# Pacing of the early embedding-row gathers on the GpSimd queue, and the start of the MLP weight loads

A Trainium2 kernel in raw Bass, reviewed for correctness before it was run.

## The reference

~~~python
import numpy as np
import jax
import jax.numpy as jnp
def _softmax(x, axis=-1):
    return jax.nn.softmax(x, axis=axis)
def _gelu(x):
    return jax.nn.gelu(x, approximate=True)
def _silu(x):
    return jax.nn.silu(x)
def _sigmoid(x):
    return jax.nn.sigmoid(x)
def _layernorm(x, axis=-1, eps=1e-05):
    m = jnp.mean(x, axis=axis, keepdims=True)
    v = jnp.var(x, axis=axis, keepdims=True)
    return (x - m) / jnp.sqrt(v + eps)
def _scatter_add(tgt, idx, src, axis=0):
    return tgt.at[idx].add(src)
def _segment_sum(src, seg, n):
    return jax.ops.segment_sum(src, seg, n)
kernel_name = 'mk_dlrm_tower_d1_rec_r8_b8f143'
def setup_inputs(seed: int=0):
    np.random.seed(seed)
    _w = jnp.asarray
    def _rec_inputs():
        import jax
        import jax.numpy as jnp
        _tk = jax.random.key(seed)
        dense_ctx = jax.random.normal(jax.random.fold_in(_tk, 190), (2048, 16), jnp.float32)
        ids = jnp.stack([jax.random.randint(jax.random.fold_in(_tk, 200 + f), (2048,), 0, v, jnp.int32) for f, v in enumerate([1000, 125000, 12500, 12500, 1000, 1250, 1000, 1000, 12500, 1000, 1000, 1000, 1250, 125000, 1000, 1000, 125000, 1250, 125000, 1250, 1250, 125000, 125000, 12500, 1000, 12500, 1000, 125000, 1250, 1000, 1000, 1000, 1250, 1000, 1250, 1250, 1250, 1000, 12500])], axis=1)
        tbl_0 = 0.05 * jax.random.normal(jax.random.fold_in(_tk, 500 + 0), (1000, 32), jnp.float32)
        tbl_1 = 0.05 * jax.random.normal(jax.random.fold_in(_tk, 500 + 1), (125000, 32), jnp.float32)
        tbl_2 = 0.05 * jax.random.normal(jax.random.fold_in(_tk, 500 + 2), (12500, 32), jnp.float32)
        tbl_3 = 0.05 * jax.random.normal(jax.random.fold_in(_tk, 500 + 3), (12500, 32), jnp.float32)
        tbl_4 = 0.05 * jax.random.normal(jax.random.fold_in(_tk, 500 + 4), (1000, 32), jnp.float32)
        tbl_5 = 0.05 * jax.random.normal(jax.random.fold_in(_tk, 500 + 5), (1250, 32), jnp.float32)
        tbl_6 = 0.05 * jax.random.normal(jax.random.fold_in(_tk, 500 + 6), (1000, 32), jnp.float32)
        tbl_7 = 0.05 * jax.random.normal(jax.random.fold_in(_tk, 500 + 7), (1000, 32), jnp.float32)
        tbl_8 = 0.05 * jax.random.normal(jax.random.fold_in(_tk, 500 + 8), (12500, 32), jnp.float32)
        tbl_9 = 0.05 * jax.random.normal(jax.random.fold_in(_tk, 500 + 9), (1000, 32), jnp.float32)
        tbl_10 = 0.05 * jax.random.normal(jax.random.fold_in(_tk, 500 + 10), (1000, 32), jnp.float32)
        tbl_11 = 0.05 * jax.random.normal(jax.random.fold_in(_tk, 500 + 11), (1000, 32), jnp.float32)
        tbl_12 = 0.05 * jax.random.normal(jax.random.fold_in(_tk, 500 + 12), (1250, 32), jnp.float32)
        tbl_13 = 0.05 * jax.random.normal(jax.random.fold_in(_tk, 500 + 13), (125000, 32), jnp.float32)
        tbl_14 = 0.05 * jax.random.normal(jax.random.fold_in(_tk, 500 + 14), (1000, 32), jnp.float32)
        tbl_15 = 0.05 * jax.random.normal(jax.random.fold_in(_tk, 500 + 15), (1000, 32), jnp.float32)
        tbl_16 = 0.05 * jax.random.normal(jax.random.fold_in(_tk, 500 + 16), (125000, 32), jnp.float32)
        tbl_17 = 0.05 * jax.random.normal(jax.random.fold_in(_tk, 500 + 17), (1250, 32), jnp.float32)
        tbl_18 = 0.05 * jax.random.normal(jax.random.fold_in(_tk, 500 + 18), (125000, 32), jnp.float32)
        tbl_19 = 0.05 * jax.random.normal(jax.random.fold_in(_tk, 500 + 19), (1250, 32), jnp.float32)
        tbl_20 = 0.05 * jax.random.normal(jax.random.fold_in(_tk, 500 + 20), (1250, 32), jnp.float32)
        tbl_21 = 0.05 * jax.random.normal(jax.random.fold_in(_tk, 500 + 21), (125000, 32), jnp.float32)
        tbl_22 = 0.05 * jax.random.normal(jax.random.fold_in(_tk, 500 + 22), (125000, 32), jnp.float32)
        tbl_23 = 0.05 * jax.random.normal(jax.random.fold_in(_tk, 500 + 23), (12500, 32), jnp.float32)
        tbl_24 = 0.05 * jax.random.normal(jax.random.fold_in(_tk, 500 + 24), (1000, 32), jnp.float32)
        tbl_25 = 0.05 * jax.random.normal(jax.random.fold_in(_tk, 500 + 25), (12500, 32), jnp.float32)
        tbl_26 = 0.05 * jax.random.normal(jax.random.fold_in(_tk, 500 + 26), (1000, 32), jnp.float32)
        tbl_27 = 0.05 * jax.random.normal(jax.random.fold_in(_tk, 500 + 27), (125000, 32), jnp.float32)
        tbl_28 = 0.05 * jax.random.normal(jax.random.fold_in(_tk, 500 + 28), (1250, 32), jnp.float32)
        tbl_29 = 0.05 * jax.random.normal(jax.random.fold_in(_tk, 500 + 29), (1000, 32), jnp.float32)
        tbl_30 = 0.05 * jax.random.normal(jax.random.fold_in(_tk, 500 + 30), (1000, 32), jnp.float32)
        tbl_31 = 0.05 * jax.random.normal(jax.random.fold_in(_tk, 500 + 31), (1000, 32), jnp.float32)
        tbl_32 = 0.05 * jax.random.normal(jax.random.fold_in(_tk, 500 + 32), (1250, 32), jnp.float32)
        tbl_33 = 0.05 * jax.random.normal(jax.random.fold_in(_tk, 500 + 33), (1000, 32), jnp.float32)
        tbl_34 = 0.05 * jax.random.normal(jax.random.fold_in(_tk, 500 + 34), (1250, 32), jnp.float32)
        tbl_35 = 0.05 * jax.random.normal(jax.random.fold_in(_tk, 500 + 35), (1250, 32), jnp.float32)
        tbl_36 = 0.05 * jax.random.normal(jax.random.fold_in(_tk, 500 + 36), (1250, 32), jnp.float32)
        tbl_37 = 0.05 * jax.random.normal(jax.random.fold_in(_tk, 500 + 37), (1000, 32), jnp.float32)
        tbl_38 = 0.05 * jax.random.normal(jax.random.fold_in(_tk, 500 + 38), (12500, 32), jnp.float32)
        _rk = jax.random.fold_in(_tk, 7)
        W_top1 = 0.0363456 * jax.random.normal(jax.random.fold_in(_tk, 801), (757, 512), jnp.float32)
        W_top2 = 0.0441942 * jax.random.normal(jax.random.fold_in(_tk, 802), (512, 256), jnp.float32)
        W_top3 = 0.0625 * jax.random.normal(jax.random.fold_in(_tk, 803), (256, 1), jnp.float32)
        b_top1 = jnp.zeros((512,), jnp.float32)
        b_top2 = jnp.zeros((256,), jnp.float32)
        return (dense_ctx, ids, tbl_0, tbl_1, tbl_2, tbl_3, tbl_4, tbl_5, tbl_6, tbl_7, tbl_8, tbl_9, tbl_10, tbl_11, tbl_12, tbl_13, tbl_14, tbl_15, tbl_16, tbl_17, tbl_18, tbl_19, tbl_20, tbl_21, tbl_22, tbl_23, tbl_24, tbl_25, tbl_26, tbl_27, tbl_28, tbl_29, tbl_30, tbl_31, tbl_32, tbl_33, tbl_34, tbl_35, tbl_36, tbl_37, tbl_38, W_top1, b_top1, W_top2, b_top2, W_top3)
    dense_ctx, ids, tbl_0, tbl_1, tbl_2, tbl_3, tbl_4, tbl_5, tbl_6, tbl_7, tbl_8, tbl_9, tbl_10, tbl_11, tbl_12, tbl_13, tbl_14, tbl_15, tbl_16, tbl_17, tbl_18, tbl_19, tbl_20, tbl_21, tbl_22, tbl_23, tbl_24, tbl_25, tbl_26, tbl_27, tbl_28, tbl_29, tbl_30, tbl_31, tbl_32, tbl_33, tbl_34, tbl_35, tbl_36, tbl_37, tbl_38, W_top1, b_top1, W_top2, b_top2, W_top3 = _rec_inputs()
    def _L0_rec_setup():
        import jax, jax.numpy as jnp
        import numpy as np
        F = 39
        def _pair_indices(f):
            row, col = ([], [])
            for i in range(f - 1):
                for j in range(i + 1, f):
                    row.append(i)
                    col.append(j)
            return (np.array(row, np.int32), np.array(col, np.int32))
        ROW, COL = _pair_indices(F)
        key = jax.random.key(seed)
        k1, k2 = jax.random.split(key)
        B, k = (1024, 32)
        P = F * (F - 1) // 2
        inputs = jax.random.normal(k1, (B, F, k), dtype=jnp.float32)
        w = jax.random.normal(k2, (k, P, k), dtype=jnp.float32)
        return {'inputs': inputs, 'w': w}
    _L0_rec_all = _L0_rec_setup()
    _L0_rec_in = {k: v for k, v in _L0_rec_all.items() if k in ('w',)}
    del _L0_rec_all
    return {'dense_ctx': dense_ctx, 'ids': ids, 'tbl_0': tbl_0, 'tbl_1': tbl_1, 'tbl_2': tbl_2, 'tbl_3': tbl_3, 'tbl_4': tbl_4, 'tbl_5': tbl_5, 'tbl_6': tbl_6, 'tbl_7': tbl_7, 'tbl_8': tbl_8, 'tbl_9': tbl_9, 'tbl_10': tbl_10, 'tbl_11': tbl_11, 'tbl_12': tbl_12, 'tbl_13': tbl_13, 'tbl_14': tbl_14, 'tbl_15': tbl_15, 'tbl_16': tbl_16, 'tbl_17': tbl_17, 'tbl_18': tbl_18, 'tbl_19': tbl_19, 'tbl_20': tbl_20, 'tbl_21': tbl_21, 'tbl_22': tbl_22, 'tbl_23': tbl_23, 'tbl_24': tbl_24, 'tbl_25': tbl_25, 'tbl_26': tbl_26, 'tbl_27': tbl_27, 'tbl_28': tbl_28, 'tbl_29': tbl_29, 'tbl_30': tbl_30, 'tbl_31': tbl_31, 'tbl_32': tbl_32, 'tbl_33': tbl_33, 'tbl_34': tbl_34, 'tbl_35': tbl_35, 'tbl_36': tbl_36, 'tbl_37': tbl_37, 'tbl_38': tbl_38, 'W_top1': W_top1, 'b_top1': b_top1, 'W_top2': W_top2, 'b_top2': b_top2, 'W_top3': W_top3, 'L0_rec_w': _L0_rec_in['w']}
def reference(dense_ctx, ids, tbl_0, tbl_1, tbl_2, tbl_3, tbl_4, tbl_5, tbl_6, tbl_7, tbl_8, tbl_9, tbl_10, tbl_11, tbl_12, tbl_13, tbl_14, tbl_15, tbl_16, tbl_17, tbl_18, tbl_19, tbl_20, tbl_21, tbl_22, tbl_23, tbl_24, tbl_25, tbl_26, tbl_27, tbl_28, tbl_29, tbl_30, tbl_31, tbl_32, tbl_33, tbl_34, tbl_35, tbl_36, tbl_37, tbl_38, W_top1, b_top1, W_top2, b_top2, W_top3, L0_rec_w):
    import jax
    import jax.numpy as jnp
    def _L0_rec_ref(inputs, w):
        import jax, jax.numpy as jnp
        import numpy as np
        F = 39
        def _pair_indices(f):
            row, col = ([], [])
            for i in range(f - 1):
                for j in range(i + 1, f):
                    row.append(i)
                    col.append(j)
            return (np.array(row, np.int32), np.array(col, np.int32))
        ROW, COL = _pair_indices(F)
        p = inputs[:, ROW, :]
        q = inputs[:, COL, :]
        return jnp.einsum('bpc,apc,bpa->bp', p, w, q)
    e = jnp.stack([tbl_0[ids[:, 0]], tbl_1[ids[:, 1]], tbl_2[ids[:, 2]], tbl_3[ids[:, 3]], tbl_4[ids[:, 4]], tbl_5[ids[:, 5]], tbl_6[ids[:, 6]], tbl_7[ids[:, 7]], tbl_8[ids[:, 8]], tbl_9[ids[:, 9]], tbl_10[ids[:, 10]], tbl_11[ids[:, 11]], tbl_12[ids[:, 12]], tbl_13[ids[:, 13]], tbl_14[ids[:, 14]], tbl_15[ids[:, 15]], tbl_16[ids[:, 16]], tbl_17[ids[:, 17]], tbl_18[ids[:, 18]], tbl_19[ids[:, 19]], tbl_20[ids[:, 20]], tbl_21[ids[:, 21]], tbl_22[ids[:, 22]], tbl_23[ids[:, 23]], tbl_24[ids[:, 24]], tbl_25[ids[:, 25]], tbl_26[ids[:, 26]], tbl_27[ids[:, 27]], tbl_28[ids[:, 28]], tbl_29[ids[:, 29]], tbl_30[ids[:, 30]], tbl_31[ids[:, 31]], tbl_32[ids[:, 32]], tbl_33[ids[:, 33]], tbl_34[ids[:, 34]], tbl_35[ids[:, 35]], tbl_36[ids[:, 36]], tbl_37[ids[:, 37]], tbl_38[ids[:, 38]]], axis=1)
    z = _L0_rec_ref(e, L0_rec_w)
    z = z.reshape(z.shape[0], -1)
    h = jnp.concatenate([z, dense_ctx], axis=1)
    h = jnp.maximum(h @ W_top1 + b_top1, 0.0)
    h = jnp.maximum(h @ W_top2 + b_top2, 0.0)
    y = h @ W_top3
    return y
_drawn_inputs = setup_inputs
def setup_inputs(seed=0):
    import zlib
    import numpy as np
    out = dict(_drawn_inputs(seed))
    spreads = {'b_top1': (0.0, 0.1), 'b_top2': (0.0, 0.1)}
    factors = {}
    for name, (base, spread) in spreads.items():
        noise = np.random.default_rng([zlib.crc32(name.encode()), seed]).standard_normal(out[name].shape)
        drawn = base * np.exp(spread * noise) if base else spread * noise
        out[name] = jnp.asarray(drawn.astype(out[name].dtype))
    for name, factor in factors.items():
        out[name] = (out[name] * factor).astype(out[name].dtype)
    return out
~~~

## The kernel before

This version passed the check below.

Parts that the change does not touch are left out, as marked.

~~~python
import numpy as np
import concourse.bass as bass
from concourse import mybir
from contextlib import ExitStack
P = 128
F = 39
D = 32
B = 2048
NB = 512
NT = B // NB
TPG = NB // P
C = P // D
NG = -(-F // C)
DENSE = 16
H1, H2 = 512, 256
PAIRS = F * (F - 1) // 2
HG, HOT = 7, 3
HP, HK = 125, 8
def fields_in(g):
    return min(C, F - C * g)
HOT_TABLES = {1: ((0, 8), (1, 10), (2, 8), (3, 8)), 2: ((1, 8), (2, 8), (3, 8)), 7: ((0, 10), (1, 8), (2, 8), (3, 8)),
              8: ((0, 10), (1, 8), (2, 10), (3, 10))}
HOT_CHUNKS = sorted(HOT_TABLES)
HOT_SLICES = {g: tuple(n for q, n in HOT_TABLES[g]) for g in HOT_CHUNKS}
def hot(c):
    return c[1] in HOT_TABLES
def gathered(c):
    taken = [q for q, n in HOT_TABLES[c[1]]] if hot(c) else []
    return [q for q in range(fields_in(c[1])) if q not in taken]
def slices_of(g):
    return max(HOT_SLICES[g])
def slice_fields(g, k):
    return [x for x, n in enumerate(HOT_SLICES[g]) if n > k]
HOT_COLS = {}
HOT_ROWS = {}
HOT_FIELD_COLS = 0
HOT_TABLE_ROWS = 0
for g in HOT_CHUNKS:
    HOT_COLS[g] = HOT_FIELD_COLS
    HOT_FIELD_COLS += TPG * len(HOT_SLICES[g])
    for x, n in enumerate(HOT_SLICES[g]):
        HOT_ROWS[g, x] = HOT_TABLE_ROWS
        HOT_TABLE_ROWS += n
PHASES = (0, 1, 2, 3, 7, 8, 4, 5, 6, 9)
def units_of_phase(n):
    g = PHASES[n]
    earlier = PHASES[:n]
    against = [(y, g, C * y + q) for y in earlier if y > g for q in range(fields_in(y))]
    own = [(g, gi, C * g + q) for q in range(fields_in(g)) for gi in sorted(x for x in earlier if x < g) + [g] if C * gi < C * g + q]
    return against + own
UNITS = [u for n in range(NG) for u in units_of_phase(n)]
NU = len(UNITS)
assert sorted(UNITS) == sorted((j // C, gi, j) for j in range(F) for gi in range(j // C + 1) if C * gi < j)
J_FIRST = [min(u for u in range(NU) if UNITS[u][0] == g) for g in range(NG)]
J_LAST = [max(u for u in range(NU) if UNITS[u][0] == g) for g in range(NG)]
UPS = 2
NS = NU // UPS
UPB = 4
NBAT = NU // UPB
SPB = UPB // UPS
UPT = P // C
NZ = -(-(PAIRS + DENSE) // P)
def place_sums():
    free = [(t, v % 4, C * (v // 4)) for t in range(NZ) for v in range(UPT)
            if not (t == NZ - 1 and v % 4 == 0 and C * (v // 4) < DENSE)]
    places, rest = [], []
    for g, gi, j in UNITS:
        n = min(C, j - C * gi)
        rest = [r for r in rest if not free or r[0][0] == free[0][0]]
        fits = sorted((r for r in rest if r[1] >= n), key=lambda r: r[1]) if n < C else []
        if fits:
            (tile, quad, row), room = fits[0]
            rest.remove(fits[0])
        else:
            (tile, quad, row), room = free.pop(0), C
        places.append((tile, quad, row))
        if room > n:
            rest.append(((tile, quad, row + n), room - n))
    return places
PLACES = place_sums()
SELW = 2 * D - 1
ER = 4
PW = 8
NPW = NU // PW
WR = 4
ES = 4
PACED_FROM, PACE_LEAD = 96, 40
E4_SLOT = {0: 0, 1: 2, 2: 3, 3: 1, 7: 2, 8: 3, 4: 0, 5: 1, 6: 0, 9: 1}
OS = 3
PR = 4
TWO_PLACES = (0, 1, 2, 3, 7)
PREP_UNITS = [(16 * k, min(NU, 16 * k + 16)) for k in range(-(-NU // 16))]
PREPS_FIRST = 2
PREPS = {max(4 * k - 11, 3 * k - 6 if k < 4 else 5): k for k in range(PREPS_FIRST, len(PREP_UNITS))}
PREP_LOADS = {max(3, 4 * k - 15): k for k in range(4, len(PREP_UNITS))}
BEGIN = (1, 0, 2)
FIRST_TILE = ((7, 0, None, (0, 0, 0, 1, 1, 1, 2, 2, 2, 2)), (3, 0, 3, ()), (8, 0, None, (5, 5, 6, 6, 7, 7, 8, 8, 9, 9)),
              (4, 0, 12, ()), (1, 1, None, (13, 13, 14, 14, 15, 16, 16, 17, 18, 18)), (5, 0, 20, ()),
              (2, 1, 21, (21, 22, 22, 23, 24, 25, 26, 26)), (6, 0, 28, ()),
              (7, 1, None, (29, 30, 31, 31, 32, 33, 33, 34, 35, 35)), (9, 0, 36, ()), (0, 1, 42, ()), (3, 1, 48, ()))
OTHER_TILES = ((8, 0, None, (1, 2, 3, 4, 5, 6, 7, 7, 8, 8)), (4, 0, 10, ()),
               (1, 1, None, (11, 12, 13, 14, 15, 16, 17, 18, 19, 19)), (5, 0, 20, ()),
               (2, 1, 21, (21, 22, 23, 24, 25, 26, 27, 27)), (6, 0, 28, ()),
               (7, 1, None, (29, 30, 31, 32, 33, 34, 35, 35, 36, 36)), (9, 0, 37, ()), (0, 1, 42, ()), (3, 1, 48, ()))
LAST_TABLE_BATCH = 2
MADE = ((0, 1), (0, 0), (0, 2), (0, 3), (0, 7))
MADE_FIRST = 2
MADE_IN = {0: (((0, 2), 0),), 1: (((0, 2), 1),), 4: (((0, 3), 0), ((0, 3), 1)), 5: (((0, 7), 0),), 6: (((0, 7), 1),)}
MLP_WEIGHTS_BATCH = 44
TABLE_SPLIT = ((0, 112), (112, HP))
def chunks_of_tile(t):
    return [x for x in (OTHER_TILES if t else FIRST_TILE) if t + x[1] < NT]
ORDER = [(0, g) for g in BEGIN] + [(t + nxt, g) for t in range(NT) for g, nxt, turn, slices in chunks_of_tile(t)]
POS = {c: n for n, c in enumerate(ORDER)}
GATHERED = [c for c in ORDER if gathered(c)]
GPOS = {c: n for n, c in enumerate(GATHERED)}
LOOKED = [c for c in ORDER if hot(c)]
LPOS = {c: n for n, c in enumerate(LOOKED)}
LOOK_BEFORE = {c: sum(slices_of(x[1]) for x in LOOKED[:n]) for n, c in enumerate(LOOKED)}
assert len(ORDER) == NT * NG == len(POS)
PAUSES = PACED_FROM - 1 - sum(TPG * len(gathered(c)) for c in GATHERED[:2])
def rows_count(c):
    n = GPOS[c]
    return sum(16 * TPG * len(gathered(GATHERED[x])) for x in range(n % ER, n + 1, ER))
def stores_to(n):
    return len([m for m in range(n + 1) if (m - n) % 2 == 0 and ORDER[m] not in MADE])
def halves_before(c, half):
    n = MADE.index(c)
    return [(MADE[n - 1], half)] if 0 < n < MADE_FIRST else [] if n <= MADE_FIRST and half == 0 else [(MADE[n - (half == 0)], 1 - half)]
def e4_before(c):
    t, g = c
    same = [x for x in PHASES if E4_SLOT[x] == E4_SLOT[g]]
    n = same.index(g)
    return (t, same[n - 1]) if n else (t - 1, same[-1]) if t else None
def e4_loads(c):
    same = [x for x in PHASES if E4_SLOT[x] == E4_SLOT[c[1]]]
    return len(same) * c[0] + same.index(c[1]) + 1
TURNS, TAKES, COMPLETE, INDICES, STACKS = {}, {}, {}, {}, {}
LAST_SLICE = {}
for t in range(NT):
    for g, nxt, turn, slices in chunks_of_tile(t):
        c = (t + nxt, g)
        if turn is not None:
            TURNS.setdefault(NBAT * t + turn, []).append(c)
        for k, b in enumerate(slices):
            TAKES.setdefault(NBAT * t + b, []).append((c, k))
        COMPLETE.setdefault(NBAT * t + max(slices or (turn,)), []).append(c)
        if slices:
            LAST_SLICE[c] = NBAT * t + max(slices)
for c in LOOKED[3:]:
    INDICES.setdefault(LAST_SLICE.get(LOOKED[LPOS[c] - 2], -1) + 1, []).append(c)
for b, cs in COMPLETE.items():
    for c in cs:
        if c in MADE:
            continue
        x = e4_before(c)
        free = NBAT * x[0] + J_LAST[x[1]] // UPB + 1 if x else 0
        STACKS.setdefault(max(b + 2, free), []).append(c)
MLP = ([(1, m, k) for m in range(H1 // P) for k in range(NZ)]
       + [(2, m, k) for m in range(H2 // P) for k in range(H1 // P)]
       + [(3, 0, k) for k in range(H2 // P)])
LAYER_INPUTS = {1: NZ, 2: H1 // P, 3: H2 // P}
ITEM = {(1, m): m for m in range(H1 // P)} | {(2, m): H1 // P + m for m in range(H2 // P)} | {(3, 0): H1 // P + H2 // P}
NI = len(ITEM)
def spread_mlp(last):
    work = {}
    for b in range(3, 39 if last else 48):
        slices = sum(list(x[3]).count(b) for x in OTHER_TILES if not (last and x[1]))
        work[b] = 3 * slices + (3 if any(x[2] == b for x in OTHER_TILES) else 0)
    taken = []
    for n in range(len(MLP)):
        b = min(work, key=lambda b: (work[b], b))
        work[b] += 4
        taken.append(b)
    return sorted(taken)
MLP_AT = {last: spread_mlp(last) for last in (False, True)}
def mlp_pieces(batch, last):
    return [piece for piece, b in zip(MLP, MLP_AT[last]) if b == batch]
def ends_tile(tile):
    return max(u for u in range(NU) if PLACES[u][0] == tile)
OPENS = {u for u in range(NU) if PLACES[u][:2] not in [p[:2] for p in PLACES[:u]]}
CLOSES = {u for u in range(NU) if PLACES[u][:2] not in [p[:2] for p in PLACES[u + 1:]]}
OPENS_TILE = {u for u in OPENS if PLACES[u][0] not in [p[0] for p in PLACES[:u]]}
EARLY = {b: [(m, k) for m in range(2) for k in range(NZ - 1) if b == 40 + 5 * m + k] for b in range(40, NBAT)}
def tower(nc, tables, ids, hot_ids, hot_rows, dense, w, w1, b1, w2, b2, w3, sel_in, ident_in, y):
    F32, F32R, I32 = mybir.dt.float32, mybir.dt.float32r, mybir.dt.int32
    F16, BF16 = mybir.dt.float16, mybir.dt.bfloat16
    ALU, ACT = mybir.AluOpType, mybir.ActivationFunctionType
    with ExitStack() as ctx:
        def sb(name, shape, dt=F32):
            return ctx.enter_context(nc.sbuf_tensor(name, shape, dt))
        def sem(name):
            return ctx.enter_context(nc.semaphore(name))
        w4 = sb("w4", [P, WR, PW * P], F32R)
        eT = sb("eT", [P, NG + len(TWO_PLACES), NB])
        e_rows = sb("e_rows", [P, ER, TPG, P])
        parts = sb("parts", [P, 2, 2, NB], F32R)
        e4 = sb("e4", [P, ES, C, NB], F32R)
        prod = sb("prod", [P, PR, UPS, NB])
        zT = sb("zT", [P, 2, NZ, NB])
        h1 = sb("h1", [P, H1 // P, NB])
        w1s = sb("w1s", [P, NZ, H1])
        w2s = sb("w2s", [P, H1 // P, H2])
        w3s = sb("w3s", [P, H2 // P])
        b1s = sb("b1s", [P, H1 // P])
        b2s = sb("b2s", [P, H2 // P])
        tb = sb("tb", [P, 3, HOT_TABLE_ROWS * D], BF16)
        hot_idx = sb("hot_idx", [P, 2, C * NB], F16)
        one_hot = sb("one_hot", [P, OS, C * NB], BF16)
        idx = sb("idx", [P, NT, F * TPG], I32)
        ids16 = sb("ids16", [P, 2, P], F16)
        sel = sb("sel", [P, SELW])
        rep = sb("rep", [P, P + 2], F32R)
        ident = sb("ident", [P, P])
        dense_g = sb("dense_g", [P, NT, TPG, DENSE])
        row8 = sb("row8", [P, HK])
        row10 = sb("row10", [P, 10])
        h2 = zT[:, :, NZ - H2 // P:NZ, :]
        y_sb = h1[0:1, 0, :]
        pause = w1s[:, 0, :]
        zroom = zT[:, 1, :, :].rearrange("p k n -> p (k n)")
        hroom = h1[:, :, :].rearrange("p m n -> p (m n)")
        w_in_room = [hroom[:, k * NB:(k + 1) * NB] for k in range(2)]
        w_hi_room = [hroom[:, (2 + k) * NB:(3 + k) * NB].bitcast(F32R) for k in range(2)]
        ids_f = prod[:, 0, :, :].rearrange("p u n -> p (u n)")[:, 0:NT * HOT_FIELD_COLS]
        def table_room(g):
            first, rows = HOT_ROWS[g, 0], sum(HOT_SLICES[g])
            if g == HOT_CHUNKS[-1]:
                first = 0
            return zroom[0:HP, first * D:(first + rows) * D]
        def table_part(g, part):
            first, rows = HOT_ROWS[g, 0], sum(HOT_SLICES[g])
            return tb[0:HP, part, first * D:(first + rows) * D]
        scratch = nc.dram_tensor("scratch", (NT, NG, C, D, 2, NB), F32, kind="Internal").ap()
        w_rows = nc.dram_tensor("w_rows", (D, 2, 2, NU * P), F32, kind="Internal").ap()
        hot16 = nc.dram_tensor("hot16", (NT * HOT_FIELD_COLS, P), F16, kind="Internal").ap()
        u_ps = ctx.enter_context(nc.psum_tensor("u_ps", [P, 2, UPS, NB], F32))
        z_ps = ctx.enter_context(nc.psum_tensor("z_ps", [P, 2, NB], F32))
        t_ps = ctx.enter_context(nc.psum_tensor("t_ps", [P, NB], F32))
        m_ps = ctx.enter_context(nc.psum_tensor("m_ps", [P, NB], F32))
        end_ps = [m_ps[:, :], t_ps[:, :], u_ps[:, 0, 0, :], u_ps[:, 0, 1, :],
                  u_ps[:, 1, 0, :], u_ps[:, 1, 1, :], z_ps[:, 0, :]]
        s_idx = sem("s_idx")
        s_ident = sem("s_ident")
        s_row8 = sem("s_row8")
        s_sel = sem("s_sel")
        s_dense = sem("s_dense")
        s_mlpw = sem("s_mlpw")
        s_idf = sem("s_idf")
        s_idt = sem("s_idt")
        s_id16 = sem("s_id16")
        s_hot16 = sem("s_hot16")
        s_row = sem("s_row")
        s_table = [sem(f"s_table{g}") for g in HOT_CHUNKS]
        s_thi = sem("s_thi")
        s_tres = sem("s_tres")
        s_tmid = sem("s_tmid")
        s_tlo = sem("s_tlo")
        s_wraw = [sem(f"s_wraw{r}") for r in range(2)]
        s_whi = sem("s_whi")
        s_wlo = sem("s_wlo")
        s_wout = [sem(f"s_wout{r}") for r in range(2)]
        s_w4 = [sem(f"s_w4{r}") for r in range(WR)]
        s_rows = [sem(f"s_rows{r}") for r in range(ER)]
        s_tp = sem("s_tp")
        s_eh = sem("s_eh")
        s_et = sem("s_et")
        s_el = sem("s_el")
        s_rep = sem("s_rep")
        s_stk = sem("s_stk")
        s_scr = [sem(f"s_scr{r}") for r in range(2)]
        s_e4 = [sem(f"s_e4{r}") for r in range(ES)]
        s_pad = sem("s_pad")
        s_hidx = [sem(f"s_hidx{r}") for r in range(2)]
        s_hot = sem("s_hot")
        s_look = sem("s_look")
        s_u = sem("s_u")
        s_mul = sem("s_mul")
        s_red = sem("s_red")
        s_zc = sem("s_zc")
        s_m = sem("s_m")
        s_mc = sem("s_mc")
        s_y = sem("s_y")
        s_pause = sem("s_pause")
        def e_slot(t, g):
            return NG + TWO_PLACES.index(g) if t % 2 and g in TWO_PLACES else g
        def step_after(t, g):
            return NS * t + J_LAST[g] // UPS + 1
        block = ctx.enter_context(nc.Block())
        @block.gpsimd
        def _(pool):
            pool.wait_ge(s_idx, 16)
            paused = 0
            issued = 0
            for c in GATHERED:
                t, g = c
                r = GPOS[c] % ER
                if GPOS[c] >= ER:
                    pool.wait_ge(s_tp, GPOS[c] - ER + 1)
                for q in gathered(c):
                    f = C * g + q
                    for n in range(TPG):
                        if issued >= PACED_FROM:
                            pool.wait_ge(s_mul, issued - PACE_LEAD + 1)
                        pool.indirect_dma_start(
                            e_rows[:, r, n, D * q:D * q + D], None, tables[f],
                            bass.IndirectOffsetOnAxis(ap=idx[:, t, f * TPG + n:f * TPG + n + 1], axis=0),
                        ).then_inc(s_rows[r], 16)
                        issued += 1
                        if GPOS[c] > 1 and issued < PACED_FROM:
                            if paused:
                                pool.wait_ge(s_pause, paused)
                            nc.gpsimd.memset(pause[:, :], 0.0).then_inc(s_pause, 1)
                            paused += 1
        @block.sync
        def _(sp):
            def bring_piece(t, p):
                n = NPW * t + p
                if n >= NPW * NT:
                    return
                if t == 0:
                    prep = [k for k, (a, b) in enumerate(PREP_UNITS) if a <= PW * p < b][0]
                    sp.wait_ge(s_wout[prep % 2], 64 * (prep // 2 + 1))
                if n >= WR:
                    sp.wait_ge(s_u, (n - WR + 1) * PW // UPS)
                sp.dma_start(w4[:, n % WR, :].bitcast(F32), w_rows.rearrange("a h x n -> (a h x) n")[:, PW * P * p:PW * P * (p + 1)]
                             ).then_inc(s_w4[n % WR], 16)
            def load_table(g):
                room = table_room(g)
                for x, (q, n) in enumerate(HOT_TABLES[g]):
                    at = (HOT_ROWS[g, x] - HOT_ROWS[g, 0]) * D
                    rows = tables[C * g + q].rearrange("(p k) c -> p (k c)", k=n)
                    for a, b in TABLE_SPLIT:
                        sp.dma_start(room[a:b, at:at + n * D], rows[a:b, :]).then_inc(s_table[HOT_CHUNKS.index(g)], 16)
            def load_hot_indices(c):
                t, g = c
                n = LPOS[c]
                if n >= 2:
                    before = LOOKED[n - 2]
                    sp.wait_ge(s_hot, LOOK_BEFORE[before] + slices_of(before[1]))
                cols = len(HOT_SLICES[g]) * TPG
                first = t * HOT_FIELD_COLS + HOT_COLS[g]
                src = hot16[first:first + cols, :].rearrange("(o c) p -> o (c p)", o=1).broadcast_to([P, cols * P])
                sp.dma_start(hot_idx[:, n % 2, 0:cols * P], src).then_inc(s_hidx[n % 2], 16)
            def store_parts(c):
                t, g = c
                n = POS[c]
                rows = D * fields_in(g)
                here = scratch[t, g, 0:fields_in(g)].rearrange("j a h n -> (j a) h n")
                sp.wait_ge(s_eh, n + 1)
                sp.dma_start(here[:, 0, :], parts[0:rows, n % 2, 0, :].bitcast(F32)).then_inc(s_scr[n % 2], 16)
                sp.wait_ge(s_el, n + 1)
                sp.dma_start(here[:, 1, :], parts[0:rows, n % 2, 1, :].bitcast(F32)).then_inc(s_scr[n % 2], 16)
            def stack_chunk(c):
                t, g = c
                nj = fields_in(g)
                x = e4_before(c)
                if x:
                    sp.wait_ge(s_u, step_after(*x))
                sp.wait_ge(s_scr[POS[c] % 2], 32 * stores_to(POS[c]))
                rows = scratch[t, g, 0:nj].rearrange("j a h n -> (a h) j n")
                for x in range(2):
                    sp.dma_start(e4[x:P:2, E4_SLOT[g], 0:nj, :].bitcast(F32), rows).then_inc(s_e4[E4_SLOT[g]], 16)
            sp.dma_start(idx[:, :, :], ids.rearrange("t p n -> p t n")).then_inc(s_idx, 16)
            sp.dma_start(ident[:, :], ident_in).then_inc(s_ident, 16)
            sp.dma_start(row8[:, :], hot_rows).then_inc(s_row8, 16)
            load_table(2)
            sp.wait_ge(s_id16, 1)
            for half in range(2):
                rows = NT * HOT_FIELD_COLS // 2
                sp.dma_start(hot16[half * rows:(half + 1) * rows, :], ids16[0:rows, half, :]).then_inc(s_hot16, 16)
            sp.dma_start(sel[:, :], sel_in).then_inc(s_sel, 16)
            sp.wait_ge(s_hot16, 32)
            load_hot_indices((0, 1))
            load_hot_indices((0, 2))
            load_table(7)
            bring_piece(0, 0)
            bring_piece(0, 1)
            load_hot_indices((0, 7))
            sp.wait_ge(s_tlo, 2)
            load_table(8)
            bring_piece(0, 2)
            sp.dma_start(dense_g[:, :, :, :], dense.rearrange("t p n d -> p t (n d)").rearrange("p t (n d) -> p t n d", d=DENSE)).then_inc(s_dense, 16)
            for t in range(NT):
                for b in range(NBAT):
                    if t == 0 and b == MLP_WEIGHTS_BATCH:
                        sp.wait_ge(s_pause, PAUSES)
                        for dst, src in ((w1s[:, :, :], w1), (w2s[:, :, :], w2), (w3s[:, :], w3), (b1s[:, :], b1), (b2s[:, :], b2)):
                            sp.dma_start(dst, src).then_inc(s_mlpw, 16)
                    for c in COMPLETE.get(NBAT * t + b - 1, ()):
                        if c not in MADE:
                            store_parts(c)
                    for c in STACKS.get(NBAT * t + b, ()):
                        stack_chunk(c)
                    if b * UPB % PW == 0:
                        p = b * UPB // PW + WR - 1
                        bring_piece(t + p // NPW, p % NPW)
                    for c in INDICES.get(NBAT * t + b, ()):
                        load_hot_indices(c)
        @block.tensor
        def _(pe):
            def transpose_ids():
                pe.wait_ge(s_idf, 1)
                pe.wait_ge(s_ident, 16)
                rows = NT * HOT_FIELD_COLS // 2
                for half in range(2):
                    last = nc.tensor.transpose(m_ps[0:rows, half * P:half * P + P], ids_f[:, half * rows:(half + 1) * rows], ident[:, :])
                last.then_inc(s_idt, 1)
            def turn(c):
                pe.wait_ge(s_rows[GPOS[c] % ER], rows_count(c))
                if POS[c] > 0:
                    pe.wait_ge(s_et, POS[c])
                lo, hi = D * gathered(c)[0], D * (gathered(c)[-1] + 1)
                for b in range(TPG):
                    rows = e_rows[:, GPOS[c] % ER, b, lo:hi]
                    if lo == 0:
                        last = nc.tensor.transpose(t_ps[0:hi, b * P:b * P + P], rows, ident[:, :])
                    else:
                        last = nc.tensor.matmul(t_ps[lo:hi, b * P:b * P + P], rows, ident[:, :], start=True, stop=True,
                                                skip_group_check=True)
                last.then_inc(s_tp, 1)
            def look_up(c, k):
                t, g = c
                if k == 0 and POS[c] > 0:
                    pe.wait_ge(s_et, POS[c])
                if k == 0:
                    pe.wait_ge(s_tlo, HOT_CHUNKS.index(g) + 1)
                n = LOOK_BEFORE[c] + k
                pe.wait_ge(s_hot, n + 1)
                sizes = HOT_SLICES[g]
                for part in range(3):
                    for here, x in enumerate(slice_fields(g, k)):
                        col = (HOT_ROWS[g, x] + k) * D
                        q = HOT_TABLES[g][x][0]
                        last = nc.tensor.matmul(t_ps[D * q:D * q + D, :], tb[0:HP, part, col:col + D],
                                                one_hot[0:HP, n % OS, here * NB:(here + 1) * NB],
                                                start=k == 0 and part == 0, stop=k == sizes[x] - 1 and part == 2,
                                                skip_group_check=True)
                last.then_inc(s_look, 1)
            def make_half(c, half):
                n = POS[c]
                pe.wait_ge(s_rep, 1 + C)
                pe.wait_ge(s_el, n + 1)
                for d, k in halves_before(c, half):
                    pe.wait_ge(s_e4[E4_SLOT[d[1]]], 32 * e4_loads(d) - 16 * (1 - k))
                for i in range(UPS):
                    q = UPS * half + i
                    to = u_ps[:, half, i, :] if MADE.index(c) < MADE_FIRST else (m_ps[:, :], z_ps[:, 1, :])[i]
                    own = slice(D * q, D * q + D)
                    for h in range(2):
                        last = nc.tensor.matmul(to, rep[own, 2 - 2 * h:2 - 2 * h + P], parts[own, n % 2, h, :],
                                                start=h == 0, stop=h == 1)
                last.then_inc(s_stk, 1)
            def interact(t, n):
                s = NS * t + n
                if s >= 2:
                    pe.wait_ge(s_mul, s - 1)
                slots = [e_slot(t, UNITS[UPS * n + i][1]) for i in range(UPS)]
                for i in range(UPS):
                    u = UPS * n + i
                    g, gi, j = UNITS[u]
                    if u == J_FIRST[g]:
                        pe.wait_ge(s_e4[E4_SLOT[g]], 32 * e4_loads((t, g)))
                    if u % PW == 0:
                        p = NPW * t + u // PW
                        pe.wait_ge(s_w4[p % WR], 16 * (p // WR + 1))
                    place = i if slots[0] <= slots[1] else 1 - i
                    p = NPW * t + u // PW
                    last = nc.tensor.matmul(u_ps[:, s % 2, place, :], w4[:, p % WR, (u % PW) * P:(u % PW + 1) * P],
                                            e4[:, E4_SLOT[g], j - C * g, :], start=True, stop=True)
                last.then_inc(s_u, 1)
            def add_dense(t):
                bank = (NZ * t + NZ - 1) % 2
                pe.wait_ge(s_dense, 16)
                for b in range(TPG):
                    nc.tensor.matmul(z_ps[0:DENSE, bank, b * P:b * P + P], dense_g[:, t, b, :],
                                     ident[:, :], start=False, stop=False, skip_group_check=True)
            def reduce(t, batch):
                pe.wait_ge(s_mul, NS * t + SPB * (batch + 1))
                if batch == NBAT - 1:
                    add_dense(t)
                for n in range(SPB * batch, SPB * (batch + 1)):
                    slots = [e_slot(t, UNITS[UPS * n + i][1]) for i in range(UPS)]
                    for i in range(UPS):
                        u = UPS * n + i
                        tile, quad, row = PLACES[u]
                        z = NZ * t + tile
                        if u in OPENS_TILE and z >= 2:
                            pe.wait_ge(s_zc, z - 1)
                        place = i if slots[0] <= slots[1] else 1 - i
                        last = nc.tensor.matmul(z_ps[D * quad:D * quad + D, z % 2, :],
                                                sel[:, D - 1 - row:2 * D - 1 - row], prod[:, (NS * t + n) % PR, place, :],
                                                start=u in OPENS, stop=u in CLOSES, skip_group_check=True)
                    last.then_inc(s_red, 1)
            def mlp_piece(t, layer, m, k):
                if (layer, m, k) == (1, 0, 0):
                    pe.wait_ge(s_mlpw, 16 * 5)
                    pe.wait_ge(s_zc, NZ * (t + 1))
                elif k == 0:
                    pe.wait_ge(s_mc, NI * t + ITEM[layer, m])
                stop = k == LAYER_INPUTS[layer] - 1
                if layer == 1:
                    last = nc.tensor.matmul(m_ps[:, :], w1s[:, k, m * P:m * P + P], zT[:, t % 2, k, :], start=k == 0, stop=stop)
                elif layer == 2:
                    last = nc.tensor.matmul(m_ps[:, :], w2s[:, k, m * P:m * P + P], h1[:, k, :], start=k == 0, stop=stop)
# ... lines 506 to 509 left out
            def early_piece(t, m, k):
                if (m, k) == (0, 0):
                    pe.wait_ge(s_mc, NI * t)
                if (m, k) == (1, 0):
                    pe.wait_ge(s_et, len(ORDER))
                pe.wait_ge(s_zc, NZ * t + k + 1)
                nc.tensor.matmul(end_ps[m], w1s[:, k, m * P:m * P + P], zT[:, t % 2, k, :], start=k == 0, stop=False)
            def finish(t):
                pe.wait_ge(s_mul, NS * (t + 1))
                for m in (2, 3):
                    for k in range(NZ - 1):
                        if k == NZ - 2:
                            pe.wait_ge(s_zc, NZ * t + NZ - 1)
                        nc.tensor.matmul(end_ps[m], w1s[:, k, m * P:m * P + P], zT[:, t % 2, k, :], start=k == 0, stop=False)
                reduce(t, NBAT - 1)
                pe.wait_ge(s_zc, NZ * (t + 1))
                for m in range(H1 // P):
                    nc.tensor.matmul(end_ps[m], w1s[:, NZ - 1, m * P:m * P + P], zT[:, t % 2, NZ - 1, :],
                                     start=False, stop=True).then_inc(s_m, 1)
                for k in range(H1 // P):
# ... lines 530 to 541 left out
            for g in BEGIN:
                if gathered((0, g)):
                    turn((0, g))
                if g == BEGIN[2]:
# ... lines 546 to 575 left out
        def _(act):
            def take_chunk(c):
# ... lines 578 to 587 left out
                else:
                    act.wait_ge(s_tp, GPOS[c] + 1)
                nc.scalar.copy(parts[0:rows, n % 2, 0, :], t_ps[0:rows, :]).then_inc(s_eh, 1)
                before = t - 2 if g in TWO_PLACES else t - 1
# ... lines 592 to 594 left out
            def take_half(c, half):
# ... lines 596 to 598 left out
                if x:
                    act.wait_ge(s_u, step_after(*x))
                slot, q = E4_SLOT[c[1]], UPS * half
                if made < MADE_FIRST:
                    nc.scalar.copy(e4[:, slot, q:q + UPS, :], u_ps[:, half, :, :]).then_inc(s_e4[slot], 16)
                else:
                    nc.scalar.copy(e4[:, slot, q, :], m_ps[:, :]).then_inc(s_e4[slot], 8)
                    nc.scalar.copy(e4[:, slot, q + 1, :], z_ps[:, 1, :]).then_inc(s_e4[slot], 8)
            def load_weights(k):
                a, b = PREP_UNITS[k]
# ... lines 609 to 634 left out
            def table_high(g):
                n = HOT_CHUNKS.index(g)
                act.wait_ge(s_table[n], 16 * len(TABLE_SPLIT) * len(HOT_SLICES[g]))
                nc.scalar.copy(table_part(g, 0), table_room(g)).then_inc(s_thi, 1)
            def table_middle(g):
# ... lines 640 to 645 left out
            def take_mlp(t, layer, m, src):
                act.wait_ge(s_m, NI * t + ITEM[layer, m] + 1)
                if layer == 1:
                    if m == 0 and t > 0:
                        act.wait_ge(s_y, 16 * t)
                    nc.scalar.activation(h1[:, m, :], src, ACT.Relu, bias=b1s[:, m:m + 1]).then_inc(s_mc, 1)
# ... lines 652 to 662 left out
            for g in HOT_CHUNKS:
                for x, (q, n) in enumerate(HOT_TABLES[g]):
                    first, at = (C * g + q) * TPG, HOT_COLS[g] + TPG * x
                    last = nc.scalar.copy(f[:, :, at:at + TPG], idx[:, :, first:first + TPG])
            last.then_inc(s_idf, 1)
            act.wait_ge(s_idt, 1)
# ... lines 669 to 688 left out
            for t in range(NT):
                for b in range(NBAT):
# ... lines 691 to 694 left out
                    for tile in range(NZ):
                        done = ends_tile(tile) // UPB + 1
                        if done == b:
                            take_z(t, tile)
                        elif t and done == NBAT and b == 0:
                            take_z(t - 1, tile)
                    for c in COMPLETE.get(NBAT * t + b, ()):
# ... lines 702 to 721 left out
        def _(dve):
# ... lines 723 to 741 left out
            def one_hot_slice(c, k):
# ... lines 743 to 749 left out
                for tall in (False, True):
                    here = [(i, x) for i, x in enumerate(fields) if (HOT_SLICES[g][x] > HK) == tall]
                    for a, (i, x) in enumerate(here):
                        if a and here[a - 1][1] == x - 1:
                            continue
                        run = 1
                        while a + run < len(here) and here[a + run][1] == x + run:
                            run += 1
                        last = nc.vector.tensor_scalar(one_hot[0:HP, n % OS, i * NB:(i + run) * NB],
# ... lines 759 to 802 left out
            for t in range(NT):
                for b in range(NBAT):
                    for x in range(SPB):
                        multiply(t, SPB * b + x)
                    if t == 0 and b == 0:
                        split_chunk((0, BEGIN[2]))
                    for c in COMPLETE.get(NBAT * t + b - 1, ()):
# ... lines 810 to 819 left out
def kernel(**inputs):
# ... lines 821 to 826 left out
    def give(name, a):
        a = _np.ascontiguousarray(a)
        arrays[f"in_{name}_dram"] = a
        return nc.dram_tensor(f"in_{name}_dram", a.shape, _mybir.dt.from_np(a.dtype), kind="ExternalInput").ap()
    tables = [give(f"tbl_{f}", inputs[f"tbl_{f}"]) for f in range(F)]
    ids = _np.asarray(inputs["ids"])
    ids_in = give("ids", ids.reshape(NT, TPG, P, F).transpose(0, 2, 3, 1).reshape(NT, P, F * TPG))
    hot_fields = slice(C * HG + C - HOT, C * HG + C)
    hot_ids = give("hot_ids", ids[:, hot_fields].reshape(NT, NB, HOT).transpose(0, 2, 1))
    hot_rows = give("hot_rows", (_np.arange(P)[:, None] * HK + _np.arange(HK)).astype(_np.float32))
    dense = _np.asarray(inputs["dense_ctx"]).reshape(NT, TPG, P, DENSE).transpose(0, 2, 1, 3)
    dense_in = give("dense", dense)
    w = _np.asarray(inputs["L0_rec_w"])
# ... lines 840 to 861 left out
    y = nc.dram_tensor("out_y_dram", (NT, NB), _mybir.dt.float32, kind="ExternalOutput").ap()
    tower(nc, tables, ids_in, hot_ids, hot_rows, dense_in, w_in, w1_in, b1_in, w2_in, b2_in, w3_in, sel_in, ident_in, y)
    r = _run(nc, [arrays], core_ids=[0])
    return r.results[0]["out_y_dram"].reshape(B, 1)
~~~

## The change

The early indirect gathers, after the first two gathered chunks and before `PACED_FROM`, should not flood the DMA engines. In place of dummy memsets into `w1s` as delays, the GpSimd queue now lets gather `n` start only once gather `n - WINDOW` has landed, read from the `s_rows` counts the gathers already raise. The memsets, `s_pause` and the SyncE wait before the MLP weight loads are then no longer needed. From gather 96 on, pacing by `s_mul` stays as it was.

~~~diff
--- before.py
+++ after.py
@@ -117,17 +117,21 @@
 LOOKED = [c for c in ORDER if hot(c)]
 LPOS = {c: n for n, c in enumerate(LOOKED)}
 LOOK_BEFORE = {c: sum(slices_of(x[1]) for x in LOOKED[:n]) for n, c in enumerate(LOOKED)}
 assert len(ORDER) == NT * NG == len(POS)
-PAUSES = PACED_FROM - 1 - sum(TPG * len(gathered(c)) for c in GATHERED[:2])
+WINDOW = 2
 def rows_count(c):
     n = GPOS[c]
     return sum(16 * TPG * len(gathered(GATHERED[x])) for x in range(n % ER, n + 1, ER))
 def stores_to(n):
     return len([m for m in range(n + 1) if (m - n) % 2 == 0 and ORDER[m] not in MADE])
 def halves_before(c, half):
     n = MADE.index(c)
     return [(MADE[n - 1], half)] if 0 < n < MADE_FIRST else [] if n <= MADE_FIRST and half == 0 else [(MADE[n - (half == 0)], 1 - half)]
+GATHERS = [(c, k) for c in GATHERED for k in range(TPG * len(gathered(c)))]
+def landed(n):
+    c, k = GATHERS[n]
+    return GPOS[c] % ER, rows_count(c) - 16 * (TPG * len(gathered(c)) - 1 - k)
 def e4_before(c):
     t, g = c
     same = [x for x in PHASES if E4_SLOT[x] == E4_SLOT[g]]
     n = same.index(g)
@@ -216,9 +220,8 @@
         row8 = sb("row8", [P, HK])
         row10 = sb("row10", [P, 10])
         h2 = zT[:, :, NZ - H2 // P:NZ, :]
         y_sb = h1[0:1, 0, :]
-        pause = w1s[:, 0, :]
         zroom = zT[:, 1, :, :].rearrange("p k n -> p (k n)")
         hroom = h1[:, :, :].rearrange("p m n -> p (m n)")
         w_in_room = [hroom[:, k * NB:(k + 1) * NB] for k in range(2)]
         w_hi_room = [hroom[:, (2 + k) * NB:(3 + k) * NB].bitcast(F32R) for k in range(2)]
@@ -280,18 +283,16 @@
         s_zc = sem("s_zc")
         s_m = sem("s_m")
         s_mc = sem("s_mc")
         s_y = sem("s_y")
-        s_pause = sem("s_pause")
         def e_slot(t, g):
             return NG + TWO_PLACES.index(g) if t % 2 and g in TWO_PLACES else g
         def step_after(t, g):
             return NS * t + J_LAST[g] // UPS + 1
         block = ctx.enter_context(nc.Block())
         @block.gpsimd
         def _(pool):
             pool.wait_ge(s_idx, 16)
-            paused = 0
             issued = 0
             for c in GATHERED:
                 t, g = c
                 r = GPOS[c] % ER
@@ -299,20 +300,18 @@
                     pool.wait_ge(s_tp, GPOS[c] - ER + 1)
                 for q in gathered(c):
                     f = C * g + q
                     for n in range(TPG):
+                        if GPOS[c] > 1 and issued < PACED_FROM:
+                            slot, count = landed(issued - WINDOW)
+                            pool.wait_ge(s_rows[slot], count)
                         if issued >= PACED_FROM:
                             pool.wait_ge(s_mul, issued - PACE_LEAD + 1)
                         pool.indirect_dma_start(
                             e_rows[:, r, n, D * q:D * q + D], None, tables[f],
                             bass.IndirectOffsetOnAxis(ap=idx[:, t, f * TPG + n:f * TPG + n + 1], axis=0),
                         ).then_inc(s_rows[r], 16)
                         issued += 1
-                        if GPOS[c] > 1 and issued < PACED_FROM:
-                            if paused:
-                                pool.wait_ge(s_pause, paused)
-                            nc.gpsimd.memset(pause[:, :], 0.0).then_inc(s_pause, 1)
-                            paused += 1
         @block.sync
         def _(sp):
             def bring_piece(t, p):
                 n = NPW * t + p
@@ -383,9 +382,8 @@
             sp.dma_start(dense_g[:, :, :, :], dense.rearrange("t p n d -> p t (n d)").rearrange("p t (n d) -> p t n d", d=DENSE)).then_inc(s_dense, 16)
             for t in range(NT):
                 for b in range(NBAT):
                     if t == 0 and b == MLP_WEIGHTS_BATCH:
-                        sp.wait_ge(s_pause, PAUSES)
                         for dst, src in ((w1s[:, :, :], w1), (w2s[:, :, :], w2), (w3s[:, :], w3), (b1s[:, :], b1), (b2s[:, :], b2)):
                             sp.dma_start(dst, src).then_inc(s_mlpw, 16)
                     for c in COMPLETE.get(NBAT * t + b - 1, ()):
                         if c not in MADE:
~~~

## The check

The check is the build for the chip, then a run in the instruction-level simulator with its race detector on. The run must end, and the outputs must be finite and agree with the reference within bounds. The ways it can end:

A. it passes
B. a data race: two accesses to the same memory (SBUF, PSUM or DRAM) that nothing orders, a PSUM bank conflict among them
C. a semaphore race: a wait that different increments can meet, or an increment or clear that is not ordered with a wait and can change what the wait sees
D. deadlock or hang: instructions wait on each other for ever, whether the build finds the cycle, the simulator stops, or the run times out
E. NaN or inf turns up in an output or on the way
F. wrong values: finite, but they differ from the reference by more than the check allows
G. a read of memory that was never written or still holds another tile's data, or an access out of bounds
H. the build refuses the kernel: no space, an operand or instruction that the hardware rules do not allow, or a check of the builder such as low-precision accumulation
I. the chip stops the program with an error

## The review, before the run

**Removed pause.** The `pause` view of `w1s[:, 0, :]` and all its memsets are gone, so `sp.wait_ge(s_pause, PAUSES)` has no write left to protect. The weight loads at batch 44 still raise `s_mlpw`, and `mlp_piece` waits for `16 * 5`, the full total of five DMAs. The other borrowed rooms lie in `zT` and `h1`, not `w1s`. Safe.

**Index arithmetic.** `GATHERS` lists (chunk, k) in the order the queue issues. The gathered chunks begin (0,0) with 16 gathers, (0,2) with 4, then (0,3), (0,4), (0,5) with 16 each, (1,2) with 4, (0,6) with 16, (0,9) with 12. The new wait therefore covers gathers 20 to 95.
- `landed(18)` is slot 1, count 64 − 16 = 48.
- `landed(20)` is slot 2, count 256 − 240 = 16.
- `landed(52)` is slot 0 on its second use, 512 − 240 = 272, which is 256 + 16.

These are the counts that would hold if gathers landed strictly in order. No index is negative.

**Deadlock.** Each new wait names a count that gathers already issued will reach: the target is two gathers back. `s_tp` for the ring of four is unchanged. PE's turn of (0,3) needs only gathers 20 to 35, which need nothing new from PE. No cycle.

**Data in `e_rows`.** PE still waits for `rows_count(c)`, the sum of every gather ever put on that slot through chunk c. The next user of the slot waits for `s_tp` first. The full total can be met in only one way, so the transposes read landed rows and the values should not change.

**What the new waits identify.** This is the doubtful place. All gathers of a chunk raise the same semaphore, `.then_inc(s_rows[r], 16)`. Before the change, the only visible wait on it was PE's, at a full total. The GpSimd queue now waits at partial totals while a later gather on the same semaphore is in flight.

Take gather 22. It waits for `s_rows[2] >= 16`, meaning gather 20. Gather 21 has already been issued on `s_rows[2]` and also adds 16. Nothing orders the completion of 20 before that of 21. The Trainium skill page "DMA: Bandwidth & Descriptors" says that a DMA's 16 counts come from engines that finish independently. It adds that two DMAs in flight on one semaphore can fill each other's count, and that one queue does not order completions. So 16 may be all of gather 20, all of 21, or 8 and 8.

Gather 20 itself is worse. It waits for `s_rows[1] >= 48` with gathers 16 to 19 all issued without a wait among them, so any three of the four can meet it.

Of the 76 new waits, only those whose target ends a chunk are unambiguous: gathers 19, 35, 51, 67, 71 and 87. There the count is the slot's full total so far, and the next gather is on another slot. The other 70 can be met by different sets of increments.

No buffer depends on which gather met the wait, so the numbers would survive. A detector that examines semaphores would still object, since it judges whether a wait has one possible set of increments, not whether the kernel later uses the fact.

**Contrast in the older code.** `s_w4`, `s_e4`, `s_hidx` and `s_scr` are split by slot, so most reuse is held back until the previous transfer was consumed. `s_table` and `s_mlpw` are awaited at full totals. The new pacing departs from that discipline.

**What could save it.** The detector may regard DMAs of one GpSimd queue as completing in issue order, or may check only data accesses. Either would make this a pass.

**Numerics, shapes, PSUM, build rules.** Nothing changed; the instruction operands are the same, and a memset has gone.

Least trusted: `pool.wait_ge(s_rows[slot], count)` with `WINDOW = 2` over a semaphore shared by a whole chunk.

Chances: A 24%, B 3%, C 67%, D 3%, E 0.5%, F 1%, G 0.5%, H 0.5%, I 0.5%.

Forecast: C

## The result

The version failed with a semaphore race.

~~~text
SemaphoreRace: Pool (I-115) waits for semaphore $130 s_rows1 >= 48, which can be met by Pool (I-103) (incremented it to 16), Pool (I-106) (incremented it to 32), Pool (I-109) (incremented it to 48) and also by Pool (I-106) (incremented it to 32), Pool (I-109) (incremented it to 48), Pool (I-112) (incremented it to 64): on hardware the wait may pass after either.
~~~

## The repair

A later version passed the same check. Against the failing version:

~~~diff
--- before.py
+++ after.py
@@ -113,30 +113,28 @@
 ORDER = [(0, g) for g in BEGIN] + [(t + nxt, g) for t in range(NT) for g, nxt, turn, slices in chunks_of_tile(t)]
 POS = {c: n for n, c in enumerate(ORDER)}
 GATHERED = [c for c in ORDER if gathered(c)]
 GPOS = {c: n for n, c in enumerate(GATHERED)}
 LOOKED = [c for c in ORDER if hot(c)]
 LPOS = {c: n for n, c in enumerate(LOOKED)}
 LOOK_BEFORE = {c: sum(slices_of(x[1]) for x in LOOKED[:n]) for n, c in enumerate(LOOKED)}
 assert len(ORDER) == NT * NG == len(POS)
 WINDOW = 2
-def rows_count(c):
-    n = GPOS[c]
-    return sum(16 * TPG * len(gathered(GATHERED[x])) for x in range(n % ER, n + 1, ER))
+GATHERS = [c for c in GATHERED for k in range(TPG * len(gathered(c)))]
+def landed(n):
+    return 16 * len([m for m in range(n % WINDOW, n + 1, WINDOW) if (GPOS[GATHERS[m]] - GPOS[GATHERS[n]]) % ER == 0])
+def last_gathers(c):
+    return [max(n for n in range(w, len(GATHERS), WINDOW) if GATHERS[n] == c) for w in range(WINDOW)]
 def stores_to(n):
     return len([m for m in range(n + 1) if (m - n) % 2 == 0 and ORDER[m] not in MADE])
 def halves_before(c, half):
     n = MADE.index(c)
     return [(MADE[n - 1], half)] if 0 < n < MADE_FIRST else [] if n <= MADE_FIRST and half == 0 else [(MADE[n - (half == 0)], 1 - half)]
-GATHERS = [(c, k) for c in GATHERED for k in range(TPG * len(gathered(c)))]
-def landed(n):
-    c, k = GATHERS[n]
-    return GPOS[c] % ER, rows_count(c) - 16 * (TPG * len(gathered(c)) - 1 - k)
 def e4_before(c):
     t, g = c
     same = [x for x in PHASES if E4_SLOT[x] == E4_SLOT[g]]
     n = same.index(g)
     return (t, same[n - 1]) if n else (t - 1, same[-1]) if t else None
 def e4_loads(c):
     same = [x for x in PHASES if E4_SLOT[x] == E4_SLOT[c[1]]]
     return len(same) * c[0] + same.index(c[1]) + 1
 TURNS, TAKES, COMPLETE, INDICES, STACKS = {}, {}, {}, {}, {}
@@ -258,19 +256,19 @@
         s_thi = sem("s_thi")
         s_tres = sem("s_tres")
         s_tmid = sem("s_tmid")
         s_tlo = sem("s_tlo")
         s_wraw = [sem(f"s_wraw{r}") for r in range(2)]
         s_whi = sem("s_whi")
         s_wlo = sem("s_wlo")
         s_wout = [sem(f"s_wout{r}") for r in range(2)]
         s_w4 = [sem(f"s_w4{r}") for r in range(WR)]
-        s_rows = [sem(f"s_rows{r}") for r in range(ER)]
+        s_rows = [[sem(f"s_rows{r}_{w}") for w in range(WINDOW)] for r in range(ER)]
         s_tp = sem("s_tp")
         s_eh = sem("s_eh")
         s_et = sem("s_et")
         s_el = sem("s_el")
         s_rep = sem("s_rep")
         s_stk = sem("s_stk")
         s_scr = [sem(f"s_scr{r}") for r in range(2)]
         s_e4 = [sem(f"s_e4{r}") for r in range(ES)]
         s_pad = sem("s_pad")
@@ -296,26 +294,26 @@
             for c in GATHERED:
                 t, g = c
                 r = GPOS[c] % ER
                 if GPOS[c] >= ER:
                     pool.wait_ge(s_tp, GPOS[c] - ER + 1)
                 for q in gathered(c):
                     f = C * g + q
                     for n in range(TPG):
                         if GPOS[c] > 1 and issued < PACED_FROM:
-                            slot, count = landed(issued - WINDOW)
-                            pool.wait_ge(s_rows[slot], count)
+                            before = issued - WINDOW
+                            pool.wait_ge(s_rows[GPOS[GATHERS[before]] % ER][before % WINDOW], landed(before))
                         if issued >= PACED_FROM:
                             pool.wait_ge(s_mul, issued - PACE_LEAD + 1)
                         pool.indirect_dma_start(
                             e_rows[:, r, n, D * q:D * q + D], None, tables[f],
                             bass.IndirectOffsetOnAxis(ap=idx[:, t, f * TPG + n:f * TPG + n + 1], axis=0),
-                        ).then_inc(s_rows[r], 16)
+                        ).then_inc(s_rows[r][issued % WINDOW], 16)
                         issued += 1
         @block.sync
         def _(sp):
             def bring_piece(t, p):
                 n = NPW * t + p
                 if n >= NPW * NT:
                     return
                 if t == 0:
                     prep = [k for k, (a, b) in enumerate(PREP_UNITS) if a <= PW * p < b][0]
@@ -399,19 +397,20 @@
         def _(pe):
             def transpose_ids():
                 pe.wait_ge(s_idf, 1)
                 pe.wait_ge(s_ident, 16)
                 rows = NT * HOT_FIELD_COLS // 2
                 for half in range(2):
                     last = nc.tensor.transpose(m_ps[0:rows, half * P:half * P + P], ids_f[:, half * rows:(half + 1) * rows], ident[:, :])
                 last.then_inc(s_idt, 1)
             def turn(c):
-                pe.wait_ge(s_rows[GPOS[c] % ER], rows_count(c))
+                for n in last_gathers(c):
+                    pe.wait_ge(s_rows[GPOS[c] % ER][n % WINDOW], landed(n))
                 if POS[c] > 0:
                     pe.wait_ge(s_et, POS[c])
                 lo, hi = D * gathered(c)[0], D * (gathered(c)[-1] + 1)
                 for b in range(TPG):
                     rows = e_rows[:, GPOS[c] % ER, b, lo:hi]
                     if lo == 0:
                         last = nc.tensor.transpose(t_ps[0:hi, b * P:b * P + P], rows, ident[:, :])
                     else:
                         last = nc.tensor.matmul(t_ps[lo:hi, b * P:b * P + P], rows, ident[:, :], start=True, stop=True,
~~~

## Why

**The fault.** Two lines of the change cause it together:

`slot, count = landed(issued - WINDOW)`
`pool.wait_ge(s_rows[slot], count)`

The increments they wait for come from `.then_inc(s_rows[r], 16)`, where `r = GPOS[c] % ER`. One semaphore therefore serves every gather of a chunk. `landed` returns the count that would stand if gathers completed in issue order, but the semaphore records only how many increments arrived, not from whom.

**How the message comes about.** Chunk (0,0) has four gathered fields and issues gathers 0 to 15 on slot 0. Chunk (0,1) has none, since all four of its fields are hot. Chunk (0,2) has one, so it issues gathers 16 to 19 on slot 1. These two chunks have `GPOS` 0 and 1, so the condition `GPOS[c] > 1` keeps them free of window waits, and all four gathers of slot 1 go out with no window wait between them.

The first window wait stands before gather 20. It calls `landed(18)`: slot 1, `rows_count` 64, minus 16 · (4 − 1 − 2) = 16, which gives 48. No other Pool wait asks slot 1 for 48, because the slot's second chunk starts above 64.

So I-115 carries the wait before gather 20. The increments to 16, 32, 48 and 64 (I-103, I-106, I-109, I-112) are gathers 16 to 19. The wait means gathers 16, 17 and 18, but gathers 17, 18 and 19 also add up to 48. Nothing in the kernel makes 16 complete before 19. That is the pair of sets in the message.

By the code, the same holds for each of the 70 window waits whose target does not end a chunk, since the gather after the target is already issued on the same semaphore. Only the first is reported; the other 69 are not run one by one.

**What the repair does.** Three lines remove the fault:

- `s_rows = [[sem(f"s_rows{r}_{w}") for w in range(WINDOW)] for r in range(ER)]` splits each slot's semaphore by gather parity.
- `.then_inc(s_rows[r][issued % WINDOW], 16)` puts neighbouring gathers on different semaphores.
- The Pool wait uses `[before % WINDOW]` and the new `landed(before)`, which counts only gathers of that slot and parity.

When gather n waits, gather n − 1 is on the other parity and n is not issued. Every increment issued so far on the awaited semaphore belongs to gather n − 2 or an earlier one of its parity, and `landed` is their full total. Before gather 20 the wait is 32 on slot 1, parity 0, fed by gathers 16 and 18 alone. Before gather 22 it is 16 on slot 2, parity 0, fed by gather 20 alone. One set of increments can meet each wait, so this is a cure: the wait now proves that gather n − 2 has landed.

`last_gathers` and the loop in `turn` follow from the split. PE now waits for both parities to know that a chunk is whole. The old wait there was already at a full total, with the next use of the slot held back by `s_tp`. Turning `GATHERS` into a flat list of chunks and dropping `rows_count` is bookkeeping.

The repair does not bring back `s_pause` or the memsets and still passes, so removing them was not at fault.

**Not settled.** The message lists two sets of three, though four are possible by counting. The evidence does not show how the tool chooses the sets it prints.

## On a chip

The ambiguity is real on a chip: the Trainium skill page "DMA: Bandwidth & Descriptors" says DMAs sharing a semaphore can fill each other's counts and that one queue does not order completions. By the printed code it should not spoil values, because PE reads `e_rows` only after the full total and a slot is refilled only after `s_tp`; the window wait could merely pass while an older gather is still in flight, which loosens the pacing. No chip run is shown.

## The review in hindsight

The review was right. The step that decided it was to ask which gathers are in flight when each partial total is awaited: "Gather 20 itself is worse. It waits for `s_rows[1] >= 48` with gathers 16 to 19 all issued without a wait among them". That is the wait, the semaphore and the count in the tool's message. It also kept the safe data path apart from the unsafe wait, and so did not drift to wrong values.

One small inaccuracy: it says "The other borrowed rooms lie in `zT` and `h1`", but `ids_f` is a view of `prod`. That does not touch `w1s`, so the conclusion there stands. The sentence that a detector might treat one queue's DMAs as completing in order was left as a doubt, and the result closes it for this queue.

## What to carry to other kernels

When a change adds a wait at a partial total, list every increment that can be issued on that semaphore before the wait passes. If they come from DMAs, their sum exceeds the awaited count and nothing orders them, more than one set can meet the wait, even when all the DMAs come from one queue. A window of W DMAs in flight can use W semaphores in rotation, so that each wait stands at the full total issued so far on its own semaphore. Check this even where the wait only paces and guards no buffer, since the check judges the wait itself.
